# A change to a kernel

A Trainium2 kernel in raw Bass. Each change is traced through the code before it is run; then its result is given, and at the end why.

## The inputs

From the reference program:

~~~python
kernel_name = 'mk_macaron_d1_jaxref_r8_c8e553'
~~~

The reference program's inputs, by name, type and shape:

~~~text
L0_attn_x: float32 [4, 1024, 128]
L0_attn_W_disp: float32 [128, 256]
L0_attn_W_val: float32 [128, 128]
L0_attn_rel_pos_emb: float32 [64, 16]
L0_attn_W_strain: float32 [16, 16]
L0_attn_W_pos: float32 [16, 16]
L0_attn_W_bond: float32 [16, 1]
L0_attn_W_dmg: float32 [16, 16]
L0_attn_b_dmg: float32 [16]
L0_attn_W_dmg_out: float32 [16, 1]
L0_attn_b_dmg_out: float32 [1]
L0_attn_W_cproj: float32 [128, 128]
L0_ffn_rms_w: float32 [128]
L0_ffn_gate_w: float32 [8, 128]
L0_ffn_W1: float32 [8, 128, 512]
L0_ffn_b1: float32 [8, 512]
L0_ffn_W2: float32 [8, 512, 128]
L0_ffn_b2: float32 [8, 128]
~~~

## The kernel

This version passes the check below. Parts that the changes do not touch are left out, as marked.

~~~python
import concourse.bass as bass
from concourse import mybir
from contextlib import ExitStack
def prog(nc, x, W_disp, W_val, rel_pos_emb, W_strain, W_pos, W_bond, W_dmg, b_dmg, W_dmg_out,
         b_dmg_out, W_cproj, rms_w, gate_w, W1, b1, W2, b2, out):
    fp32 = mybir.dt.float32
    i32 = mybir.dt.int32
    u32 = mybir.dt.uint32
    ALU = mybir.AluOpType
    ACT = mybir.ActivationFunctionType
    AX = mybir.AxisListType
    B, T, D = x.shape
    HORIZON, BD = rel_pos_emb.shape
    H = W_disp.shape[1] // BD
    HS = D // H
    P = 128
    TILES = B * T // P
    TB = T // P
    HH = P // BD
    HALVES = H // HH
    BANK = 512
    NB = T // BANK
    OFFS = 16
    GROUPS = HORIZON // OFFS
    PAD = 16
    LTW = GROUPS * T + HORIZON
    KEYS = 64
    BANDW = KEYS + HORIZON
    LN_EPS = 1e-5
    RMS_EPS = 1e-6
    E, _, FF = W1.shape
    FC = FF // P
    UNROLL = 8
    EARLY = TILES - TB
    FIRST = (0, 0, EARLY)
    COUNT = (TILES, EARLY, TB)
# ... lines 37 to 46 stand in the diff
    ctx = ExitStack()
    with ctx:
        def sb(name, shape, dt=fp32):
# ... lines 50 to 52 left out
        def sem(name):
            return ctx.enter_context(nc.semaphore(name))
        def window(first, dims):
            return bass.AP(tensor=first.tensor, offset=first.offset, ap=[first.ap[0]] + dims)
        X = sb("X", [P, TILES, D])
        YT = sb("YT", [P, B * T])
# ... lines 59 to 63 left out
        LTF = [sb("LT0", [P, LTW]), sb("LT1", [P, LTW])]
        LT = [lt[:, 0:GROUPS * T].rearrange("p (g t) -> p g t", g=GROUPS) for lt in LTF]
        R = sb("R", [P, 4 * T + 4 * HH * HORIZON + 2 * 2 * HH * BANDW])
# ... lines 67 to 72 left out
        WT = [R[:, GROUPS * T + i * HH * HORIZON:GROUPS * T + (i + 1) * HH * HORIZON].rearrange(
# ... lines 74 to 78 left out
        LTS_BW = [R[:, i * 2 * HH * BANDW:(i + 1) * 2 * HH * BANDW].rearrange("p (i c) -> p i c", i=2)
# ... lines 80 to 88 left out
        UID = LTF[0][:, 0:TILES * (D + 1)].rearrange("p (n d) -> p n d", d=D + 1)
        U = UID[:, :, 0:D]
        YG = LTF[1][:, 0:TILES * D].rearrange("p (n d) -> p n d", d=D)
# ... lines 92 to 96 left out
        GTAT = (0, 0, 6 * TILES * E)
        GT = [[AF[5][:, GTAT[g] + i * COUNT[g] * E:GTAT[g] + (i + 1) * COUNT[g] * E].rearrange(
            "p (n e) -> p n e", e=E) for i in range(8)] for g in range(3)]
        XS = [AF[4][:, i * (D + 1):(i + 1) * (D + 1)] for i in range(UNROLL)]
# ... lines 101 to 106 left out
        YB = [AF[6][:, (2 + i) * D:(3 + i) * D] for i in range(4)]
        STAT = AF[4][:, 1040:1040 + 6 * TILES].rearrange("p (k n) -> p k n", k=6)
        POS = AF[4][:, 1232:1264].bitcast(u32)
        SCORE = AF[4][:, 1264:1296]
        SMALL = AF[4][:, 1296:1344].rearrange("p (k e) -> p k e", k=6)
        CNTI = AF[4][:, 1344:1352].bitcast(i32)
# ... lines 113 to 120 stand in the diff
        TRI = AF[4][:, 1664:1664 + P]
        COLS = sb("COLS", [P, E + 1 + E * FC])
        B1C = COLS[:, E + 1:E + 1 + E * FC]
        GATEW = sb("GATEW", [P, E])
        IT = sb("IT", [P, 4], i32)
# ... lines 126 to 158 left out
        SP, SD, SB = CT, ACC[0], ACC[1]
        MX = [pb("MX0", BANK), pb("MX1", BANK)]
        XT = [[MX[k][:, 0:P] for k in range(2)], [ACC[0][:, k * BANK:k * BANK + P] for k in range(2)]]
        DOWN = [ACC[1][:, k * BANK:k * BANK + D] for k in range(2)]
        LOGITS = [CT[:, 0:TILES * E], CT[:, 0:EARLY * E], MX[0][:, 0:TB * E]]
        RANKS = [MX[1][:, 0:2 * TILES * E], CT[:, BANK:BANK + 2 * EARLY * E], MX[1][:, 0:2 * TB * E]]
        xs_d = nc.dram_tensor("sorted_tokens", (SORTED[1] * P, D + 1), fp32, kind="Internal").ap()
        ys_d = nc.dram_tensor("expert_outputs", (B * T + UNROLL * P, D), fp32, kind="Internal").ap()
        flat_d = nc.dram_tensor("exponentials", (P, LTW), fp32, kind="Internal").ap()
        band_d = nc.dram_tensor("band", (TB, P, HH * BANDW), fp32, kind="Internal").ap()
        x_loaded = [sem(f"x_loaded{b}") for b in range(B)]
# ... lines 170 to 175 left out
        yt_ready = sem("yt_ready")
        norm_parts = sem("norm_parts")
        norm_moments = sem("norm_moments")
# ... lines 179 to 184 stand in the diff
        gate_logits = sem("gate_logits")
        gate_exp = sem("gate_exp")
        route_steps = sem("route_steps")
# ... lines 188 to 193 left out
        scattered = sem("scattered")
# ... lines 195 to 197 left out
        y_loaded = [sem(f"y_loaded{i}") for i in range(B)]
        x_arrived = [sem(f"x_arrived{i}") for i in range(UNROLL)]
        y_stored = [sem(f"y_stored{i}") for i in range(4)]
# ... lines 201 to 208 left out
        ffn_added = sem("ffn_added")
# ... lines 210 to 223 left out
        b_used = sem("b_used")
# ... lines 225 to 233 left out
        flat_written = sem("flat_written")
        skewed = sem("skewed")
        v_done = sem("v_done")
        v_ready = sem("v_ready")
        den_done = sem("den_done")
        recip_done = sem("recip_done")
        lts_turned = sem("lts_turned")
        wt_ready = sem("wt_ready")
        band_written = [sem(f"band_written{i}") for i in range(4)]
        bw_loaded = [sem(f"bw_loaded{i}") for i in range(2)]
        strips_done = sem("strips_done")
        num_done = sem("num_done")
        o_ready = sem("o_ready")
        cproj_done = sem("cproj_done")
        x_added = sem("x_added")
        out_stored = sem("out_stored")
        def known(u):
            return isinstance(u, int)
# ... lines 252 to 255 left out
        def columns(m, half):
            return slice(max(lag(m), half * BANK), (half + 1) * BANK)
        def later(sem_name, engine, ph, i, c, back):
            if ph > 0 or not isinstance(i, int) or UNROLL * i + c - back >= 0:
                engine.wait_ge(sem_name, ph * SORTED[0] + UNROLL * i + c - back + 1)
        def slots(engine, slot):
            for i in (0, None, LOOPS):
                held = {}
                if i is None:
                    with engine.Fori(1, LOOPS) as i:
                        for c in range(1, UNROLL + 1):
                            slot(i, c, held)
                else:
                    for c in range(1 if i else -2, UNROLL + 1):
                        slot(i, c, held)
        def inside(ph, i, c):
            return not isinstance(i, int) or 0 <= UNROLL * i + c < SORTED[ph]
        def expert_of(engine, ph, i, t, held):
# ... lines 274 to 290 stand in the diff
                        queue.wait_ge(band_written[blk % 4], 32 * (2 * v + blk // 4 + 1))
                    if v == UNITS - 1 and n >= 2:
                        queue.wait_ge(lts_turned, TB * UNITS)
                    elif 4 * v + n - 1 > 0:
                        queue.wait_ge(num_done, 4 * v + n - 1)
                    if v == 0 and n == 0:
# ... lines 297 to 302 stand in the diff
        def _(sp):
            for b in range(B):
                sp.dma_start(X[:, b * TB:(b + 1) * TB, :],
                             x[b].rearrange("(n p) d -> p n d", p=P)).then_inc(x_loaded[b], 16)
                if b == 0:
                    sp.dma_start(ROWS[0:E, :], gate_w).then_inc(rows_loaded, 16)
                    sp.dma_start(ROWS[E:E + 1, :], rms_w.unsqueeze(0)).then_inc(rows_loaded, 16)
# ... lines 310 to 312 left out
            def clear_sorted():
                sp.dma_start(xs_d.rearrange("(g p n) d -> p g (n d)", p=P, n=UNROLL),
                             SPARE.unsqueeze(1).broadcast_to([P, SORTED[1] // UNROLL, UNROLL * (D + 1)])
                             ).then_inc(xs_cleared, 16)
            def load_experts(ph):
                sp.dma_start(W1F[ph].rearrange("p (e f) -> p e f", e=E), W1.rearrange("e d f -> d e f")
                             ).then_inc(ffn_loaded, 16)
                w2 = W2F[ph].rearrange("p (e c d) -> p e c d", e=E, c=FC)
                for e in range(E):
                    sp.dma_start(w2[:, e, :, :], W2[e].rearrange("(c f) d -> f c d", c=FC)).then_inc(ffn_loaded, 16)
# ... lines 323 to 329 left out
            for h in range(HH):
                rows = slice(h * BD, (h + 1) * BD)
# ... lines 332 to 335 left out
                sp.dma_start(BDMG[rows, :], b_dmg.unsqueeze(1)).then_inc(w_loaded, 16)
# ... lines 337 to 340 left out
            sp.wait_ge(dve_const, 4)
            for hh in range(HALVES):
                for h in range(HH):
# ... lines 344 to 368 stand in the diff
                         ).then_inc(band_cleared, 16)
            def skew(v, hh):
                sp.wait_ge(exp_done, v + 1)
                if v > 0:
                    sp.wait_ge(lts_turned, TB * v)
                sp.dma_start(flat_d, LTF[hh][:, :]).then_inc(flat_written, 16)
                sp.wait_ge(flat_written, 16 * (v + 1))
                skewed_rows = bass.AP(tensor=flat_d.tensor, offset=0,
# ... lines 377 to 383 stand in the diff
                skew(v, v % 2)
# ... lines 385 to 396 stand in the diff
                    for b in range(B - 1):
                        if b == 0:
                            for k in range(4):
                                sp.wait_ge(y_stored[k], 16 * (SORTED[0] + EARLY + E) // 4)
# ... lines 401 to 409 stand in the diff
                sp.wait_ge(y_stored[k], 16 * ((SORTED[0] + SORTED[1]) // 4))
            load_outputs(1, B - 1)
            store(B - 1)
            sp.wait_ge(out_stored, 16 * B)
        @block.gpsimd
        def _(pool):
            pool.memset(SPARE, 0.0).then_inc(spare_cleared, 1)
            pool.iota(IT[:, 0:1], [[0, 1]], base=0, channel_multiplier=1).then_inc(pool_const, 1)
            pool.iota(COLI, [[1, 128]], base=0, channel_multiplier=0).then_inc(pool_const, 1)
            pool.iota(COLSI, [[1, 4], [4, 2], [0, 16]], base=0, channel_multiplier=0).then_inc(pool_const, 1)
            pool.iota(COLBI, [[1, 8], [0, 16]], base=0, channel_multiplier=0).then_inc(pool_const, 1)
            pool.iota(CMI, [[1, HORIZON + 48]], base=-48, channel_multiplier=0).then_inc(pool_const, 1)
            pool.wait_ge(spare_cleared, 1)
            pool.iota(SPAREN[:, :, D:D + 1].bitcast(i32), [[P, UNROLL]], base=B * T, channel_multiplier=1
                      ).then_inc(spare_ready, 1)
            def scatter(g):
                if g < 2:
                    pool.wait_ge(norm_ready, 2 * B * g + 1)
                    pool.iota(UID[:, :, D:D + 1].bitcast(i32), [[P, TILES]], base=0, channel_multiplier=1
# ... lines 429 to 432 left out
                for n in range(FIRST[g], FIRST[g] + COUNT[g]):
                    pool.indirect_dma_start(
                        out=xs_d, out_offset=bass.IndirectOffsetOnAxis(POS[:, n:n + 1], 0),
                        in_=UID[:, n, :], in_offset=None).then_inc(scattered, 16)
            def outputs(ph, first, last):
                for t in range(first, last):
                    pool.wait_ge(y_ready, SORTED[0] * ph + t + 1)
                    pool.indirect_dma_start(
                        out=ys_d, out_offset=bass.IndirectOffsetOnAxis(XS[t % UNROLL][:, D:D + 1].bitcast(u32), 0),
# ... lines 442 to 447 stand in the diff
                if not (known(u) and u == 0 and m < 2):
                    pool.wait_ge(d_used, QUADS * u + m - 1)
                lo = lag(m)
# ... lines 451 to 455 left out
                pool.tensor_tensor(DQ[m % 2][:, 0:n, lo:T], one, other, ALU.subtract).then_inc(diff_d, 1)
            for u in (0, 1):
                for m in range(QUADS):
                    difference(u, u, m)
            with pool.Fori(1, B) as b:
                for hh in range(HALVES):
                    for m in range(QUADS):
                        difference(2 * b + hh, hh, m)
            scatter(1)
            outputs(1, 0, SCATTER_LATE)
            scatter(2)
# ... lines 467 to 472 stand in the diff
                    act.wait_ge(gate_logits, B * ph + b - 1)
                if ph == 1 and b == B - 1:
                    for half in range(2):
                        last = act.activation(UT[1][b % 2][:, half * BANK:(half + 1) * BANK], MX[half][:, :], ACT.Copy)
                    last.then_inc(u_evacuated, 1)
                else:
                    act.activation(UT[ph][b % 2], ACC[b % 2][:, :], ACT.Copy).then_inc(u_evacuated, 1)
# ... lines 480 to 482 left out
            def expert(ph, i, c, held):
                if inside(ph, i, c + 2):
                    e = expert_of(act, ph, i, c + 2, held)
                    later(up_done, act, ph, i, c + 2, 2)
                    act.activation(W1C[ph][(c + 2) % 2], W1F[ph][:, bass.ds(e * FF, FF)], ACT.Copy).then_inc(w1_ready, 1)
                if inside(ph, i, c + 1):
# ... lines 489 to 496 stand in the diff
            act.wait_ge(ffn_loaded, 16 * (E + 2))
            slots(act, lambda i, c, held: expert(0, i, c, held))
            act.wait_ge(consts_ready, 1)
# ... lines 500 to 507 stand in the diff
            def gelu_damage(u, m):
                act.wait_ge(diff_d, QUADS * u + m + 1)
                quad = DQ[m % 2][:, 0:3 if m == 0 else 4, lag(m):T]
                act.activation(quad, quad, ACT.Gelu, bias=BDMG[:, :], scale=-1.0 if negated(m) else 1.0
                               ).then_inc(gelu_d, 1)
            def gelu_bond(u, m):
                act.wait_ge(diff_b, QUADS * u + m + 1)
                quad = BQ[m % 2][:, 0:3 if m == 0 else 4, lag(m):T]
                act.activation(quad, quad, ACT.Gelu).then_inc(gelu_b, 1)
            def damage(u, hh, jg):
                act.wait_ge(d_used, QUADS * u + 4 * jg + 4)
                if jg == 0 and not (known(u) and u < 2):
                    act.wait_ge(skewed, SKEWS * (u - 1))
                    act.wait_ge(den_done, 2 * (u - 1))
                act.activation(LT[hh][:, jg, :], SD[:, :], ACT.Tanh, bias=BOUTH[:, :], scale=0.5
                               ).then_inc(tanh_done, 1)
            def exponentials(v, hh):
                act.wait_ge(shifted, 2 * v + 2)
                act.activation(LT[hh][:, :, :], LT[hh][:, :, :], ACT.Exp).then_inc(exp_done, 1)
            def unit(u, hh, v):
                for m in range(QUADS):
# ... lines 529 to 532 left out
                    if m == 2 and v is not None:
                        exponentials(v, 1 - hh)
            unit(0, 0, None)
            unit(1, 1, 0)
# ... lines 537 to 554 stand in the diff
                    gate_exponentials(2)
        @block.vector
        def _(dve):
            dve.memset(WC[:, :, :], 0.0).then_inc(dve_const, 1)
            dve.memset(VF[:, :], 0.0).then_inc(dve_const, 1)
            dve.memset(LTF[0][:, TILES * (D + 1):LTW], 0.0).then_inc(dve_const, 1)
# ... lines 561 to 572 left out
            dve.tensor_copy(COLS[:, :], MX[0][:, 0:E + 1 + E * FC]).then_inc(weights_ready, 1)
# ... lines 574 to 576 left out
            def attention_constants():
# ... lines 578 to 593 left out
                for kind in range(2):
                    for k in range(4):
                        step(dve.tensor_scalar(WSEL[:, kind, k, :], COL[:, 0:32], -8.0 * k, ITF[:, 2:3],
                                               ALU.add, ALU.is_equal))
                        step(dve.tensor_scalar(WSEL[:, kind, k, :], WSEL[:, kind, k, :], WCOL[:, kind:kind + 1],
                                               None, ALU.mult))
                step(dve.tensor_scalar(COLB, COLB, ITF[:, 2:3], None, ALU.is_equal))
                for kind in range(2):
                    step(dve.tensor_tensor(BDW[:, kind, :].rearrange("p (h c) -> p h c", c=BD),
                                           COLB.rearrange("p (h c) -> p h c", c=BD),
                                           WREP[:, kind, :].unsqueeze(1).broadcast_to([P, HH, BD]), ALU.mult))
                dve.tensor_copy(WPOSR, WPOS.unsqueeze(1).broadcast_to([BD, HH, BD])).then_inc(consts_ready, 1)
                dve.wait_ge(pe_const, 2)
                dve.tensor_copy(RELT, MX[0][0:BD, 0:HORIZON]).then_inc(weights_ready, 1)
                dve.wait_ge(pe_const, 3)
                dve.tensor_copy(WDT.rearrange("p h c -> p (h c)"), MX[1][:, 0:HALVES * P]).then_inc(weights_ready, 1)
                dve.wait_ge(pe_const, 4)
# ... lines 611 to 646 stand in the diff
                routed[0] += 1
                dve.wait_ge(route_steps, routed[0])
            def spread(table, n):
                return table.unsqueeze(2).broadcast_to([P, n, E])
            def route_shift(g):
                n, cols = COUNT[g], slice(FIRST[g], FIRST[g] + COUNT[g])
# ... lines 653 to 657 left out
                rstep(dve.tensor_reduce(STAT[:, 0, cols], lg, AX.X, ALU.max))
                dve.tensor_tensor(GT[g][0], lg, spread(STAT[:, 0, cols], n), ALU.subtract).then_inc(gate_shifted, 1)
# ... lines 660 to 667 left out
            def route_score(g):
                cols, gt = slice(FIRST[g], FIRST[g] + COUNT[g]), GT[g]
                dve.wait_ge(gate_exp, g + 1)
                rstep(dve.tensor_reduce(STAT[:, 2, cols], gt[1], AX.X, ALU.add))
                rstep(dve.reciprocal(STAT[:, 3, cols], STAT[:, 2, cols]))
                rstep(dve.tensor_scalar(SCORE[:, cols], STAT[:, 3, cols], 0.5, None, ALU.mult))
# ... lines 674 to 696 left out
            def route_places(g, src, ends):
# ... lines 698 to 700 left out
                rstep(dve.tensor_scalar(SMALL[:, 5, :], SMALL[:, 4, :], float(P), float(ROWS0[g] * P),
                                        ALU.mult, ALU.add))
                rstep(dve.tensor_tensor(gt[7], gt[src], gt[4], ALU.subtract))
                rstep(dve.tensor_tensor(gt[7], gt[7], before, ALU.add))
                rstep(dve.tensor_tensor(gt[7], gt[7], SMALL[:, 5, :].unsqueeze(1).broadcast_to([P, n, E]), ALU.add))
                rstep(dve.tensor_tensor(gt[7], gt[7], gt[3], ALU.mult))
                rstep(dve.tensor_reduce(STAT[:, 0, cols], gt[7], AX.X, ALU.add))
                dve.tensor_copy(POS[:, cols], STAT[:, 0, cols]).then_inc(route_ready, 1)
            def route_experts(g, ends):
                k = COUNT[g] + E
                tiles = slice(ROWS0[g], ROWS0[g] + k)
                marks = MARKS[g].rearrange("p (k e) -> p k e", e=E)
                rstep(dve.tensor_tensor(marks, COL[:, 0:k].unsqueeze(2).broadcast_to([P, k, E]),
                                        ends.unsqueeze(1).broadcast_to([P, k, E]), ALU.is_ge))
                rstep(dve.tensor_reduce(EIDF[:, tiles], marks, AX.X, ALU.add))
                dve.tensor_scalar(EID[:, tiles], EIDF[:, tiles], float(E - 1), None, ALU.min).then_inc(eid_ready, 1)
# ... lines 717 to 728 stand in the diff
                    e = expert_of(dve, ph, i, c + 1, held)
                    later(up_done, dve, ph, i, c + 1, 0)
                    later(silu_done, dve, ph, i, c + 1, 2)
                    dve.tensor_tensor(HB[k].rearrange("p (f t) -> p f t", t=P),
                                      CT[:, k * BANK:(k + 1) * BANK].rearrange("p (f t) -> p f t", t=P),
                                      B1C[:, bass.ds(e * FC, FC)].unsqueeze(2).broadcast_to([P, FC, P]),
                                      ALU.add).then_inc(biased, 1)
                if inside(ph, i, c + 2):
# ... lines 737 to 739 left out
                    dve.tensor_scalar(XST[k], XT[ph][k], COLS[:, E:E + 1], None, ALU.mult).then_inc(xt_ready, 1)
                    if c < UNROLL or ph > 0:
                        expert_of(dve, ph, i, c + 2, held)
                if inside(ph, i, c):
                    k = c % 4
                    e = expert_of(dve, ph, i, c, held)
                    later(down_done, dve, ph, i, c, 0)
# ... lines 747 to 759 stand in the diff
                    dve.wait_ge(diff_d, QUADS * (u - 1))
                at = PAD + half * BANK
                bank = MX[half] if known(u) and u == 0 else MX[1]
                dve.tensor_copy(DNOW[hh][:, at - PAD + 2:at - PAD + 2 + BANK], bank[:, :])
                dve.tensor_copy(DPAD[hh][:, at:at + BANK], bank[:, :]).then_inc(dpad_ready, 1)
# ... lines 765 to 768 left out
            def difference(u, m):
                if not (known(u) and u == 0 and m < 2):
                    dve.wait_ge(b_used, QUADS * u + m - 1)
# ... lines 772 to 779 left out
            def logits(u, hh, jg):
                dve.wait_ge(tanh_done, 4 * u + jg + 1)
                dve.wait_ge(b_used, QUADS * u + 4 * jg + 4)
# ... lines 783 to 790 left out
            def out_rows(v, half):
# ... lines 792 to 794 left out
                dve.tensor_tensor(RD[:, cols], MX[half][:, :], RD[:, cols], ALU.mult).then_inc(o_ready, 1)
            def add_x(v, vb, half):
                dve.wait_ge(cproj_done, 2 * v + half + 1)
                first = vb * TB + half * TB // 2
# ... lines 799 to 801 left out
            def task(m, hh, v, vb, u=None, nxt=False):
                if v is not None:
                    if m == 0:
# ... lines 805 to 811 left out
                        dve.tensor_reduce(SPREAD, M8[:, :, :].unsqueeze(2).unsqueeze(4).broadcast_to(
                            [P, TB, OFFS, HH, 1]), AX.X, ALU.max).then_inc(max_done, 1)
# ... lines 814 to 821 left out
                    if m == 2:
                        dve.wait_ge(v_done, v + 1)
                        if known(v) and v == 0:
                            dve.wait_ge(band_cleared, 16)
                        vals = MX[0][:, :].rearrange("p (n r q e) -> p n r q e", n=TB, r=2, q=4)
# ... lines 827 to 831 left out
                if v is not None:
                    if m in (3, 4):
                        half = m - 3
                        dve.wait_ge(den_done, 2 * v + half + 1)
                        dve.reciprocal(RD[:, half * BANK:(half + 1) * BANK], MX[half][:, :]).then_inc(recip_done, 1)
# ... lines 837 to 845 stand in the diff
                    if m == 12:
                        add_x(v, vb, 0)
# ... lines 848 to 858 left out
            def unit(u, hh, v, vb, v2, vb2, nxt):
                copy_bond(u)
                difference(u, 0)
                if v2 is not None:
                    task(15, 1 - hh, v2, vb2)
                for m in range(1, QUADS):
                    if m % 4 == 1 and m > 1:
                        logits(u, hh, m // 4 - 1)
                    if m == 1 and v is not None:
# ... lines 868 to 898 stand in the diff
            dve.wait_ge(ffn_loaded, 2 * 16 * (E + 2))
            held = {}
            for c in range(-2, SORTED[1] + 1):
                expert(1, 0, c, held)
                for half in range(2):
                    if c == NUMERATORS[half] + 1:
                        out_rows(UNITS - 1, half)
                    if c == ADD_X[half]:
# ... lines 907 to 919 stand in the diff
                if c == ROUTE + 2:
# ... lines 921 to 930 stand in the diff
            pe.wait_ge(rows_loaded, 48)
            pe.transpose(MX[0][:, 0:E + 1 + E * FC], ROWS[:, :], IDENT[0:E + 1 + E * FC, 0:E + 1 + E * FC]).then_inc(pe_const, 1)
            pe.wait_ge(weights_ready, 2)
            def attention_constants():
                pe.wait_ge(consts_ready, 1)
                pe.wait_ge(w_loaded, WL)
                pe.transpose(MX[0][0:BD, 0:HORIZON], REL[:, :], IDENT[0:HORIZON, 0:HORIZON]).then_inc(pe_const, 1)
                for hh in range(HALVES):
                    last = pe.transpose(MX[1][:, hh * P:(hh + 1) * P], WDISP[:, hh * P:(hh + 1) * P], IDENT[:, :])
                last.then_inc(pe_const, 1)
                pe.wait_ge(weights_ready, 4)
                pe.matmul(MX[0][:, 0:HORIZON], WPOSR[:, :, :].rearrange("p h c -> p (h c)"), RELT[:, :],
# ... lines 943 to 950 left out
            def turn(r, b):
                pe.wait_ge(norm_ready, B * r + b + 1)
                for n in range(TB):
                    to = MX[n // 4][:, n % 4 * P:(n % 4 + 1) * P] if (r, b) == (2, B - 1) else \
                        ACC[b % 2][:, n * P:(n + 1) * P]
                    last = pe.transpose(to, U[:, b * TB + n, :], IDENT[:, :])
                last.then_inc(u_transposed, 1)
            def gate_matmuls(ph, b, g):
                pe.wait_ge(u_evacuated, B * ph + b + 1)
                for n in range(TB):
                    at = (b * TB + n - FIRST[g]) * E
                    last = pe.matmul(LOGITS[g][:, at:at + E], UT[ph][b % 2][:, n * P:(n + 1) * P], GATEW[:, :],
                                     start=True, stop=True)
                last.then_inc(gate_logits, 1)
            def gate(ph, b):
                if b >= 2:
                    pe.wait_ge(u_evacuated, B * ph + b - 1)
                turn(2 * ph, b)
                gate_matmuls(ph, b, ph)
# ... lines 970 to 975 left out
            def expert(ph, i, c, held):
# ... lines 977 to 985 left out
                if inside(ph, i, c + 2):
                    k = (c + 2) % 2
                    pe.wait_ge(x_arrived[(c + 2) % UNROLL],
                               16 * ((SORTED[0] // UNROLL) * ph + i + (c + 2) // UNROLL + 1))
                    later(xt_ready, pe, ph, i, c + 2, 2)
                    pe.transpose(XT[ph][k], XS[(c + 2) % UNROLL][:, 0:D], IDENT[:, :]).then_inc(x_turned, 1)
# ... lines 992 to 1017 left out
            def bond(u, b, hh):
                if not (known(u) and u == 0):
                    pe.wait_ge(diff_b, QUADS * u)
# ... lines 1021 to 1037 left out
            def reduce_damage(u, m):
                if m % 4 == 0 and not (known(u) and u == 0 and m == 0):
                    pe.wait_ge(tanh_done, 4 * u + m // 4)
                pe.wait_ge(gelu_d, QUADS * u + m + 1)
                reduce(m, 1, DQ[m % 2], SD).then_inc(d_used, 1)
            def reduce_bond(u, m):
                if m % 4 == 0 and not (known(u) and u == 0 and m == 0):
                    pe.wait_ge(logits_ready, 4 * u + m // 4)
                pe.wait_ge(gelu_b, QUADS * u + m + 1)
# ... lines 1047 to 1050 left out
                reduce(m, 0, BQ[m % 2], SB).then_inc(b_used, 1)
# ... lines 1052 to 1067 left out
            def values(v, vb, hh):
# ... lines 1069 to 1071 left out
                last.then_inc(v_done, 1)
# ... lines 1073 to 1082 left out
            def numerators(v, c):
                pe.wait_ge(bw_loaded[c % 2], 16 * (2 * v + c // 2 + 1))
                bands = LTS_BW[c - 2].rearrange("p i (h c) -> p i h c", h=HH) if v == UNITS - 1 and c >= 2 else \
                    BW[c % 2]
                def strip(i, z, r, q, bank, at, first, width, start):
                    blk = 2 * c + i
# ... lines 1089 to 1094 left out
                for n, z in enumerate((0, 1) if c % 2 == 0 else (1, 0)):
                    if n:
                        pe.wait_ge(strips_done, 4 * v + c + 1)
                    for i in range(2):
                        blk = 2 * c + i
# ... lines 1100 to 1118 left out
            def piece(m, hh, v, vb, u=None, nxt=None):
# ... lines 1120 to 1154 left out
                if 6 <= m <= 9 and some:
                    if m == 6:
                        pe.wait_ge(skewed, SKEWS * (v + 1))
                    for blk in (2 * (m - 6), 2 * (m - 6) + 1):
                        if blk >= 2:
                            pe.wait_ge(wt_ready, TB * v + blk - 1)
                        elif lead:
                            pe.wait_ge(max_part, 8 * u + blk + 1)
                        else:
                            pe.wait_ge(recip_done, 2 * v + blk + 1)
                        turn_skewed(v, blk)
                if m == 10 and lead:
                    if some:
                        pe.wait_ge(wt_ready, TB * v + TB)
# ... lines 1169 to 1172 left out
                if m == 11 and some:
                    if lead:
                        pe.wait_ge(max_part, 8 * u + 4)
                    else:
                        pe.wait_ge(wt_ready, TB * v + TB)
# ... lines 1178 to 1198 left out
            def unit(u, hh, v, vb, nxt):
                for m in range(QUADS):
                    if m == QUADS - 1 and nxt is not None:
                        bond(u + 1, nxt, 1 - hh)
                    reduce_damage(u, m)
                    piece(m, hh, v, vb, u, nxt)
                    reduce_bond(u, m)
            for half in range(2):
                damage_half(0, 0, 0, half)
            bond(0, 0, 0)
            pe.wait_ge(g0_ready, 2)
# ... lines 1210 to 1221 stand in the diff
            pe.wait_ge(ffn_loaded, 2 * 16 * (E + 2))
            held = {}
            for c in range(-2, SORTED[1] + 1):
                if c == EARLY + E:
                    pe.wait_ge(eid_ready, 3)
                expert(1, 0, c, held)
                for half in range(2):
                    if c == NUMERATORS[half]:
                        numerators(UNITS - 1, 2 * half)
                        numerators(UNITS - 1, 2 * half + 1)
                    if c == CPROJ[half]:
                        cproj(UNITS - 1, 1, half)
                if c == TURN:
                    turn(2, B - 1)
                if c == GATE:
# ... lines 1237 to 1259 left out
~~~

## The check

Each version is built for the chip and then run in the instruction-level simulator with its race detector on. The run must end, and the outputs must be finite and agree with the reference within bounds. A version can fail by a data race, a semaphore race, a deadlock, NaN or inf, wrong values, a read of memory that it has not written, or a refusal by the build. The simulator fills memory that was never written with NaN and refuses most reads of bytes that still belong to an earlier tile.

## Change 1, to the kernel above

~~~diff
--- before.py
+++ after.py
@@ -37,10 +37,11 @@
     SORTED = (TILES + E, TILES + 2 * E)
     ROWS0 = (0, 0, EARLY + E)
     LOOPS = SORTED[0] // UNROLL - 1
-    NUMERATORS, CPROJ = (6, 10), (8, 12)
-    ADD_X, TURN, GATE, SHIFT, RANK, ROUTE = (9, 13), 16, 17, 18, 20, 21
-    SCATTER_LATE = 27
-    ADD_EARLY = 43
+    NUMERATORS, CPROJ = (7, 11), (9, 13)
+    ADD_X, TURN, GATE, SHIFT, RANK, ROUTE = (10, 14), 17, 18, 19, 20, 21
+    SCATTER_LATE = 25
+    ADD_EARLY = 38
+    NORMS = (((0, 1), (2, 3)), ((0,), (1, 2, 3)), ((0, 1, 2), (3,)))
     UNITS = 2 * B
     QUADS = 16
     SKEWS = 16
@@ -113,8 +114,10 @@
         EIDF = AF[4][:, 1352:1400]
         EID = AF[4][:, 1400:1448].bitcast(i32)
         PARTS = AF[4][:, 1448:1496].rearrange("p (n k) -> p n k", k=6)
-        MOMENTS = AF[4][:, 1496:1512].rearrange("p (n k) -> p n k", k=2)
-        ARG, ROOT, STEP = (AF[4][:, 1512 + 8 * k:1520 + 8 * k] for k in range(3))
+        STEP = AF[4][:, 1448:1496]
+        ARG = AF[4][:, 1496:1528]
+        MOMENTS = AF[4][:, 1920:1984].rearrange("p (n k) -> p n k", k=2)
+        ROOT, BIAS = AF[4][:, 1984:2016], AF[4][:, 2016:2048]
         MARKS = [AF[2][:, 0:SORTED[0] * E], AF[5][:, GTAT[2]:GTAT[2] + (EARLY + E) * E],
                  AF[4][:, 1792:1792 + (TB + E) * E]]
         ONES = AF[4][:, 1536:1536 + P]
@@ -179,6 +182,9 @@
         norm_args = sem("norm_args")
         norm_roots = sem("norm_roots")
         norm_newton = sem("norm_newton")
+        norm_biased = sem("norm_biased")
+        late_scaled = sem("late_scaled")
+        late_added = sem("late_added")
         norm_ready = sem("norm_ready")
         u_transposed = sem("u_transposed")
         u_evacuated = sem("u_evacuated")
@@ -274,17 +280,22 @@
             if t not in held:
                 held[t] = engine.value_load(EID[0:1, bass.ds(UNROLL * i + t, 1)], min_val=0, max_val=E - 1)
             return held[t]
+        def norm_group(r, g):
+            return sum(len(groups) for groups in NORMS[0:r]) + g + 1
+        def wt_slot(v, n):
+            return YT[:, (n - 4) * BANK:(n - 3) * BANK].rearrange("p (h j) -> p h j", h=HH) \
+                if v == UNITS - 1 and n >= 4 else WT[n % 4]
         def band_slot(v, n):
             return LTS_BW[n - 2] if v == UNITS - 1 and n >= 2 else BWF[n % 2]
-        def bands(queue, v):
-            for op in ("w0", "w1", "w2", "w3", "r0", "w4", "w5", "r1", "w6", "w7", "r2", "r3"):
+        def bands(queue, v, ops=("w0", "w1", "w2", "w3", "r0", "w4", "w5", "r1", "w6", "w7", "r2", "r3")):
+            for op in ops:
                 n = int(op[1])
                 if op[0] == "w":
                     queue.wait_ge(wt_ready, TB * v + n + 1)
                     for z in range(P // KEYS):
                         to = bass.AP(tensor=band_d.tensor, offset=(n * P + z * KEYS) * HH * BANDW,
                                      ap=[[HH * BANDW + 1, KEYS], [BANDW, HH], [1, HORIZON]])
-                        queue.dma_start(to, WT[n % 4][z * KEYS:(z + 1) * KEYS, :, :]
+                        queue.dma_start(to, wt_slot(v, n)[z * KEYS:(z + 1) * KEYS, :, :]
                                      ).then_inc(band_written[n % 4], 16)
                 else:
                     for blk in (2 * n, 2 * n + 1):
@@ -297,6 +308,9 @@
                         queue.wait_ge(xs_cleared, 32)
                     queue.dma_start(band_slot(v, n), band_d[2 * n:2 * n + 2].rearrange("i s c -> s i c")
                                  ).then_inc(bw_loaded[n % 2], 16)
+        def load_tile(queue, ph, i, c):
+            queue.dma_start(XS[c], xs_d[bass.ds((UNROLL * i + c) * P, P), :] if ph == 0 else
+                            xs_d[(UNROLL * i + c) * P:(UNROLL * i + c + 1) * P, :]).then_inc(x_arrived[c], 16)
         block = ctx.enter_context(nc.Block())
         WL = 16 * (1 + 5 * HH + 4 + 2 * HH)
         @block.sync
@@ -344,25 +358,24 @@
                     row = 32 * (h % 4) + 16 * (h // 4)
                     first = (hh * HH + h) * HS
                     sp.dma_start(WC[row:row + HS, hh, :], W_cproj[first:first + HS, :]).then_inc(w_loaded, 16)
-            def load_tile(ph, i, c):
-                sp.dma_start(XS[c], xs_d[bass.ds((UNROLL * i + c) * P, P), :] if ph == 0 else
-                             xs_d[(UNROLL * i + c) * P:(UNROLL * i + c + 1) * P, :]).then_inc(x_arrived[c], 16)
             def load_outputs(ph, b):
                 sp.dma_start(YG[:, b * TB:(b + 1) * TB, :],
                              ys_d[b * T:(b + 1) * T, :].rearrange("(n p) d -> p n d", p=P)).then_inc(y_loaded[b], 16)
             def sorted_tiles():
                 sp.wait_ge(scattered, 16 * TILES)
                 for c in range(UNROLL):
-                    load_tile(0, 0, c)
+                    load_tile(sp, 0, 0, c)
                 with sp.Fori(0, LOOPS) as i:
                     for c in range(UNROLL):
                         sp.wait_ge(y_stored[c % 4], 16 * (2 * i + c // 4 + 1))
-                        load_tile(0, i + 1, c)
+                        load_tile(sp, 0, i + 1, c)
                 for k in range(4):
                     sp.wait_ge(y_stored[k], 16 * (SORTED[0] // 4))
                 for b in range(B):
                     load_outputs(0, b)
             sorted_tiles()
+            for b in range(B):
+                sp.wait_ge(y_loaded[b], 16)
             clear_sorted()
             sp.dma_start(band_d.rearrange("n s c -> s n c"),
                          VF[:, 0:HH * BANDW].unsqueeze(1).broadcast_to([P, TB, HH * BANDW])
@@ -377,7 +390,7 @@
                                       ap=[[HH * LTW + 1, OFFS], [LTW, HH], [T + OFFS, GROUPS], [1, T]])
                 sp.dma_start(LTS, skewed_rows).then_inc(skewed, 16)
             def store(b):
-                sp.wait_ge(ffn_added, B + b + 1)
+                sp.wait_ge(ffn_added, b + 2)
                 sp.dma_start(out[b].rearrange("(n p) d -> p n d", p=P),
                              X[:, b * TB:(b + 1) * TB, :]).then_inc(out_stored, 16)
             for v in range(UNITS - 1):
@@ -385,12 +398,15 @@
                 bands(sp, v)
             sp.wait_ge(d_used, QUADS * UNITS)
             load_experts(1)
-            skew(UNITS - 1, 1)
-            sp.wait_ge(v_done, UNITS)
             sp.wait_ge(diff_d, QUADS * UNITS)
             load_biases(1)
-            sp.wait_ge(scattered, 16 * (TILES + EARLY))
-            for n in range(SORTED[1]):
+            skew(UNITS - 1, 1)
+            bands(sp, UNITS - 1, ("w0", "w1", "w2", "w3", "w4", "w5", "w6", "w7", "r0", "r1"))
+            for n in range(UNROLL, SORTED[1]):
+                if n == UNROLL + 2:
+                    bands(sp, UNITS - 1, ("r2",))
+                if n == UNROLL + 4:
+                    bands(sp, UNITS - 1, ("r3",))
                 if n == EARLY + E:
                     sp.wait_ge(scattered, 16 * 2 * TILES)
                 if n == SORTED[1] - UNROLL:
@@ -401,9 +417,8 @@
                             sp.wait_ge(den_done, 2 * UNITS)
                             sp.wait_ge(flat_written, 16 * UNITS)
                         load_outputs(1, b)
-                if n >= UNROLL:
-                    sp.wait_ge(y_stored[n % 4], 16 * ((SORTED[0] + n - UNROLL) // 4 + 1))
-                load_tile(1, n // UNROLL, n % UNROLL)
+                sp.wait_ge(y_stored[n % 4], 16 * ((SORTED[0] + n - UNROLL) // 4 + 1))
+                load_tile(sp, 1, n // UNROLL, n % UNROLL)
             for b in range(B - 1):
                 store(b)
             for k in range(4):
@@ -442,6 +457,13 @@
                         in_=YB[t % 4], in_offset=None).then_inc(y_stored[t % 4], 16)
             scatter(0)
             outputs(0, 0, SORTED[0])
+            for b in range(1, B):
+                pool.wait_ge(y_loaded[b], 16)
+                tiles = slice(b * TB, (b + 1) * TB)
+                pool.tensor_tensor(YG[:, tiles, :], YG[:, tiles, :], SCORE[:, tiles].unsqueeze(2).broadcast_to(
+                    [P, TB, D]), ALU.mult).then_inc(late_scaled, 1)
+                pool.wait_ge(late_scaled, b)
+                pool.tensor_tensor(X[:, tiles, :], X[:, tiles, :], YG[:, tiles, :], ALU.add).then_inc(late_added, 1)
             def difference(u, hh, m):
                 if m == 0:
                     pool.wait_ge(dpad_ready, 2 * u + 2)
@@ -467,6 +489,12 @@
             outputs(1, SCATTER_LATE, SORTED[1])
         @block.scalar
         def _(act):
+            def apply_norm(r, b):
+                act.wait_ge(norm_biased, norm_group(r, [b in batches for batches in NORMS[r]].index(True)))
+                for n in range(b * TB, (b + 1) * TB):
+                    last = act.activation(U[:, n, :], X[:, n, :], ACT.Identity, bias=BIAS[:, n:n + 1],
+                                          scale=ROOT[:, n:n + 1])
+                last.then_inc(norm_ready, 1)
             def evacuate(ph, b):
                 act.wait_ge(u_transposed, 2 * B * ph + b + 1)
                 if b >= 2:
@@ -489,8 +517,11 @@
                     later(biased, act, ph, i, c + 1, 0)
                     later(down_done, act, ph, i, c + 1, 2)
                     act.activation(HS_[ph][(c + 1) % 2], HB[(c + 1) % 2], ACT.Silu).then_inc(silu_done, 1)
-            for b in range(B):
-                evacuate(0, b)
+            for batches in NORMS[0]:
+                for b in batches:
+                    apply_norm(0, b)
+                for b in batches:
+                    evacuate(0, b)
             gate_exponentials(0)
             act.wait_ge(eid_ready, 1)
             act.wait_ge(weights_ready, 6)
@@ -500,8 +531,11 @@
             def tokens(b):
                 act.wait_ge(u_transposed, B + b + 1)
                 act.activation(YT[:, b * T:(b + 1) * T], ACC[b % 2][:, :], ACT.Copy).then_inc(yt_ready, 1)
-            for b in range(B):
-                tokens(b)
+            for batches in NORMS[1]:
+                for b in batches:
+                    apply_norm(1, b)
+                for b in batches:
+                    tokens(b)
             act.wait_ge(weights_ready, 6)
             act.activation(G0[:, 0:1], BDMG[:, :], ACT.Gelu).then_inc(g0_ready, 1)
             act.activation(G0[:, 1:2], PCOL[:, HORIZON - 1:HORIZON], ACT.Gelu).then_inc(g0_ready, 1)
@@ -537,18 +571,24 @@
             with act.Fori(1, B) as b:
                 for hh in range(HALVES):
                     unit(2 * b + hh, hh, 2 * b + hh - 1)
-            exponentials(UNITS - 1, 1)
+            for b in range(B - 1):
+                apply_norm(2, b)
             for b in range(B - 1):
                 evacuate(1, b)
+            exponentials(UNITS - 1, 1)
             gate_exponentials(1)
-            bands(act, UNITS - 1)
             act.wait_ge(eid_ready, 2)
+            act.wait_ge(scattered, 16 * (TILES + EARLY))
+            for c in range(UNROLL):
+                load_tile(act, 1, 0, c)
             act.wait_ge(ffn_loaded, 2 * 16 * (E + 2))
             held = {}
             for c in range(-2, SORTED[1] + 1):
                 if c == EARLY + E - 2:
                     act.wait_ge(eid_ready, 3)
                 expert(1, 0, c, held)
+                if c == TURN - 1:
+                    apply_norm(2, B - 1)
                 if c == TURN:
                     evacuate(1, B - 1)
                 if c == SHIFT:
@@ -611,36 +651,39 @@
                 dve.tensor_copy(PCOL[:, :], MX[0][:, 0:HORIZON]).then_inc(weights_ready, 1)
                 dve.wait_ge(pe_const, 5)
                 dve.tensor_copy(F[:, :, :, :].rearrange("p h k c -> p (h k c)"), MX[1][:, :]).then_inc(weights_ready, 1)
-            def norm(r, b, rms):
+            def moments(r, b):
                 n = B * r + b + 1
                 for t in range(TB):
                     last = dve.bn_stats(PARTS[:, t, :], X[:, b * TB + t, :])
                 last.then_inc(norm_parts, 1)
                 dve.wait_ge(norm_parts, n)
                 for t in range(TB):
-                    last = dve.bn_aggr(MOMENTS[:, t, :], PARTS[:, t, :])
+                    last = dve.bn_aggr(MOMENTS[:, b * TB + t, :], PARTS[:, t, :])
                 last.then_inc(norm_moments, 1)
                 dve.wait_ge(norm_moments, n)
+            def roots(r, g, rms):
+                n = norm_group(r, g)
+                first, last = NORMS[r][g][0] * TB, (NORMS[r][g][-1] + 1) * TB
+                arg, root, bias = (x[:, first:last] for x in (ARG, ROOT, BIAS))
+                step_ = STEP[:, 0:last - first]
                 slope, base = (1.0 + RMS_EPS, RMS_EPS * LN_EPS) if rms else (1.0, LN_EPS)
-                dve.tensor_scalar(ARG, MOMENTS[:, :, 1], slope, base, ALU.mult, ALU.add).then_inc(norm_args, 1)
+                dve.tensor_scalar(arg, MOMENTS[:, first:last, 1], slope, base, ALU.mult, ALU.add).then_inc(norm_args, 1)
                 dve.wait_ge(norm_args, n)
-                bits = ROOT.bitcast(i32)
-                dve.tensor_scalar(bits, ARG.bitcast(i32), 1, None, ALU.logical_shift_right).then_inc(norm_roots, 1)
+                bits = root.bitcast(i32)
+                dve.tensor_scalar(bits, arg.bitcast(i32), 1, None, ALU.logical_shift_right).then_inc(norm_roots, 1)
                 dve.wait_ge(norm_roots, 2 * n - 1)
                 dve.tensor_scalar(bits, bits, -1.0, float(0x5f3759df), ALU.mult, ALU.add).then_inc(norm_roots, 1)
                 dve.wait_ge(norm_roots, 2 * n)
                 k = 9 * (n - 1)
                 for i in range(3):
-                    dve.tensor_tensor(STEP, ROOT, ROOT, ALU.mult).then_inc(norm_newton, 1)
+                    dve.tensor_tensor(step_, root, root, ALU.mult).then_inc(norm_newton, 1)
                     dve.wait_ge(norm_newton, k + 3 * i + 1)
-                    dve.scalar_tensor_tensor(STEP, STEP, -0.5, ARG, ALU.mult, ALU.mult).then_inc(norm_newton, 1)
+                    dve.scalar_tensor_tensor(step_, step_, -0.5, arg, ALU.mult, ALU.mult).then_inc(norm_newton, 1)
                     dve.wait_ge(norm_newton, k + 3 * i + 2)
-                    dve.scalar_tensor_tensor(ROOT, STEP, 1.5, ROOT, ALU.add, ALU.mult).then_inc(norm_newton, 1)
+                    dve.scalar_tensor_tensor(root, step_, 1.5, root, ALU.add, ALU.mult).then_inc(norm_newton, 1)
                     dve.wait_ge(norm_newton, k + 3 * i + 3)
-                for t in range(TB):
-                    last = dve.tensor_scalar(U[:, b * TB + t, :], X[:, b * TB + t, :], MOMENTS[:, t, 0:1],
-                                             ROOT[:, t:t + 1], ALU.subtract, ALU.mult)
-                last.then_inc(norm_ready, 1)
+                dve.scalar_tensor_tensor(bias, MOMENTS[:, first:last, 0], -1.0, root, ALU.mult, ALU.mult
+                                         ).then_inc(norm_biased, 1)
             routed = [0]
             def rstep(ins):
                 ins.then_inc(route_steps, 1)
@@ -717,12 +760,14 @@
                 dve.wait_ge(eid_ready, g + 1)
             def route(g):
                 route_shift(g)
+                if g == 1:
+                    task(2, 0, UNITS - 1, B - 1)
                 route_pick(g)
-                route_score(g)
                 src = route_sums(g)
                 ends = route_ends(g, src)
                 route_places(g, src, ends)
                 route_experts(g, ends)
+                route_score(g)
             def expert(ph, i, c, held):
                 if inside(ph, i, c + 1):
                     k = (c + 1) % 2
@@ -747,13 +792,14 @@
                     if ph > 0 or not isinstance(i, int) or UNROLL * i + c - 4 >= 0:
                         dve.wait_ge(y_stored[k], 16 * ((SORTED[0] // 4) * ph + 2 * i + c // 4))
                     dve.tensor_tensor(YB[k], DOWN[c % 2], B2S[ph][:, bass.ds(e * D, D)], ALU.add).then_inc(y_ready, 1)
-            def add_outputs(ph, b):
-                dve.wait_ge(y_loaded[b], 16 * (ph + 1))
-                for n in range(b * TB, (b + 1) * TB):
-                    last = dve.scalar_tensor_tensor(X[:, n, :], YG[:, n, :], SCORE[:, n:n + 1], X[:, n, :],
-                                                    ALU.mult, ALU.add)
-                last.then_inc(ffn_added, 1)
-                dve.wait_ge(ffn_added, B * ph + b + 1)
+            def add_outputs(ph, first, last):
+                for n in range(first, last):
+                    if n % TB == 0:
+                        dve.wait_ge(y_loaded[n // TB], 16 * (ph + 1))
+                    added = dve.scalar_tensor_tensor(X[:, n, :], YG[:, n, :], SCORE[:, n:n + 1], X[:, n, :],
+                                                     ALU.mult, ALU.add)
+                    if n % TB == TB - 1:
+                        added.then_inc(ffn_added, 1)
             def copy_damage(u, hh, half):
                 dve.wait_ge(damage_proj_done, 2 * u + half + 1)
                 if not (known(u) and u < 2):
@@ -837,9 +883,9 @@
                     if 6 <= m <= 9:
                         for blk in (2 * (m - 6), 2 * (m - 6) + 1):
                             dve.wait_ge(lts_turned, TB * v + blk + 1)
-                            if not (known(v) and v == 0 and blk < 4):
+                            if not (known(v) and (v == 0 and blk < 4 or v == UNITS - 1 and blk >= 4)):
                                 dve.wait_ge(band_written[blk % 4], 32 * (2 * v + blk // 4))
-                            dve.tensor_copy(WT[blk % 4], MX[blk % 2][:, :].rearrange("p (j h) -> p h j", h=HH)
+                            dve.tensor_copy(wt_slot(v, blk), MX[blk % 2][:, :].rearrange("p (j h) -> p h j", h=HH)
                                             ).then_inc(wt_ready, 1)
                     if m == 11:
                         out_rows(v, 0)
@@ -868,31 +914,38 @@
                         logits(v, 1 - hh, 3)
                     difference(u, m)
                     task(m - 1, hh, v, vb, u, nxt)
-            for b in range(B):
-                dve.wait_ge(x_loaded[b], 16)
-                norm(0, b, True)
+            for g, batches in enumerate(NORMS[0]):
+                for b in batches:
+                    dve.wait_ge(x_loaded[b], 16)
+                    moments(0, b)
+                roots(0, g, True)
             route(0)
             attention_constants()
             dve.wait_ge(ffn_loaded, 16 * (E + 2))
             slots(dve, lambda i, c, held: expert(0, i, c, held))
-            for b in range(B):
-                add_outputs(0, b)
-                norm(1, b, False)
+            add_outputs(0, 0, TB)
+            dve.wait_ge(ffn_added, 1)
+            moments(1, 0)
+            roots(1, 0, False)
+            for b in range(1, B):
+                dve.wait_ge(late_added, b)
+                moments(1, b)
+            roots(1, 1, False)
             for half in range(2):
                 copy_damage(0, 0, half)
             for u in range(UNITS):
                 v = u - 1 if u > 0 else None
                 v2 = u - 2 if u > 1 else None
                 unit(u, u % 2, v, (u - 1) // 2, v2, (u - 2) // 2, u < UNITS - 1)
+            dve.wait_ge(b_used, QUADS * UNITS - 1)
+            for b in range(B - 1):
+                moments(2, b)
+            dve.wait_ge(flat_written, 16 * (UNITS - 1))
+            roots(2, 0, True)
             task(15, 1, UNITS - 2, B - 1)
             logits(UNITS - 1, 1, 3)
             for m in (0, 1):
                 task(m, 0, UNITS - 1, B - 1)
-            dve.wait_ge(flat_written, 16 * (UNITS - 1))
-            for b in range(B - 1):
-                norm(2, b, True)
-                if b == 0:
-                    task(2, 0, UNITS - 1, B - 1)
             route(1)
             for m in range(3, 10):
                 task(m, 0, UNITS - 1, B - 1)
@@ -907,13 +960,14 @@
                         add_x(UNITS - 1, B - 1, half)
                 if c == ADD_X[1]:
                     dve.wait_ge(x_added, 2 * UNITS)
-                    norm(2, B - 1, True)
+                    moments(2, B - 1)
+                if c == ADD_X[1] + 1:
+                    roots(2, 1, True)
                 if c == SHIFT:
                     route_shift(2)
                 if c == SHIFT + 1:
                     route_pick(2)
                 if c == ROUTE:
-                    route_score(2)
                     src = route_sums(2)
                 if c == ROUTE + 1:
                     ends = route_ends(2, src)
@@ -921,10 +975,10 @@
                     route_places(2, src, ends)
                 if c == ROUTE + 3:
                     route_experts(2, ends)
-                if c == ADD_EARLY:
-                    for b in range(B - 1):
-                        add_outputs(1, b)
-            add_outputs(1, B - 1)
+                    route_score(2)
+                if c >= ADD_EARLY:
+                    add_outputs(1, min(EARLY, 3 * (c - ADD_EARLY)), min(EARLY, 3 * (c - ADD_EARLY) + 3))
+            add_outputs(1, EARLY, TILES)
         @block.tensor
         def _(pe):
             pe.wait_ge(consts_ffn, 1)
@@ -1210,12 +1264,17 @@
             for u in range(UNITS):
                 v = u - 1 if u > 0 else None
                 unit(u, u % 2, v, (u - 1) // 2, (u + 1) // 2 if u < UNITS - 1 else None)
-            for m in range(5):
-                piece(m, 0, UNITS - 1, B - 1)
-            for b in range(B - 1):
-                gate(1, b)
+            piece(0, 0, UNITS - 1, B - 1)
+            for b in (0, 1):
+                turn(2, b)
+            piece(1, 0, UNITS - 1, B - 1)
+            gate_matmuls(1, 0, 1)
+            turn(2, 2)
+            for b in (1, 2):
+                gate_matmuls(1, b, 1)
+            piece(2, 0, UNITS - 1, B - 1)
             ranks(1)
-            for m in range(5, 10):
+            for m in range(3, 10):
                 piece(m, 0, UNITS - 1, B - 1)
             pe.wait_ge(wt_ready, TB * UNITS)
             pe.wait_ge(eid_ready, 2)
~~~

### Trace

1. The hunks in order.
 - Constants: the late-phase slots move (`NUMERATORS` 7, 11; `SCATTER_LATE` 25; `ADD_EARLY` 38), and `NORMS` groups batches.
 - AF[4]: `STEP` shares `PARTS`; `ARG`, `MOMENTS`, `ROOT` widen to all tiles, and `BIAS` is new.
 - New semaphores `norm_biased`, `late_scaled`, `late_added`.
 - `wt_slot` sends blocks 4 to 7 of the last unit to `YT`; `bands` takes an op list; `load_tile` takes a queue.
 - Sync: waits `y_loaded`, loses the `v_done` wait, issues the last unit's bands, loads tiles from 8.
 - Pool: scales and adds batches 1 to 3 of phase 0.
 - Scalar: applies the norm and loads the first eight tiles.
 - Vector: norm split into `moments` and `roots`; `route_score` last; `add_outputs` by tile.
 - Tensor: the last unit's pieces and gate interleave.

2. Sizes. `EIDF` has 48 columns = `TILES + 2 * E`; with TILES = 32 and E = 8, TB = 8 and B = 4. `MOMENTS` 1920:1984 is 32 x 2; `ROOT` and `BIAS` are 32 each, ending at 2048. `MARKS[2]` is 1792 + 16 * 8 = 1920, which just touches. `ARG` ends at 1528, below `ONES` at 1536. `STEP` needs at most 24 of 48 columns. `GT[0]` in AF[5] also reaches 8 * 256 = 2048, so a width of 2048 is plausible; the declaration of `AF` is left out.

3. Does `STEP` destroy live `PARTS`? `roots` follows `dve.wait_ge(norm_moments, n)`, so aggregation has finished. The next `moments` follows the wait on the last Newton step, which is the last reader of `STEP`. No clash.

4. Semaphore numbers. `norm_group` gives 1, 2 / 3, 4 / 5, 6. `norm_roots` reaches 2n and `norm_newton` 9n. `norm_parts` and `norm_moments` run 1 to 12 in code order, because (2, 3) comes last. Scalar waits `norm_biased` for its group before reading X, `ROOT` and `BIAS`. The bias is -mean * root, and Identity computes root * x + bias: the old value.

5. Phase 0, first norm. Scalar applies batches 0 and 1, evacuates both, then 2 and 3. `evacuate(0, 2)` waits `gate_logits` 1, which Tensor raises after evacuation 1. No cycle. In round 1 the groups are (0) and (1, 2, 3), with `turn` reading U after `norm_ready`. The Tensor lines between those turns are left out.

6. Pool's new adds: for b = 1, 2, 3 it waits `y_loaded[b]` 16, multiplies YG in place, waits `late_scaled` b, adds into X and raises `late_added`. The Trainium skill's GPSIMD page warns that consecutive Pool instructions are no barrier between cores; the wait covers the YG read after write. Is SCORE ready? `y_loaded` follows `y_stored`, which follows `y_ready`, issued by Vector after `route(0)`. Vector itself touches only batch 0 and waits `late_added` b before `moments(1, b)`. `ffn_added` is 1 in phase 0 and 2 to 5 in phase 1; `store(b)` waits b + 2, so the last wait is 5. Counts agree.

7. Round 2 starts early: `dve.wait_ge(b_used, QUADS * UNITS - 1)` is 127, the reduction of m = 14, the last in `BQ[0]`. Whether AF[4] lies in `BQ[0]` is left out, but 127 fits only that half. X of batches 0 to 2 was added before later differences, whose chain reaches `b_used`. U overwrites `LTF[0]`: `roots(2, 0)` waits `flat_written` 112, and Vector consumed `den_done` of unit 6 before that. Both readers of `LTF[0]` are finished when `norm_biased` 5 appears.

8. `turn(2, 1)` writes `ACC[1]`, which is `SB`. Vector reads `SB` in `logits(UNITS - 1, 1, 3)`, now after `roots(2, 0)`. Can Tensor overtake? `piece(0, ...)` precedes the turns. Vector's task 0 comes after those logits and raises `max_done`; if piece 0 consumes it, the turn is ordered. The lines of `piece` are left out, so this is not fully visible. `turn(2, 0)` writes `SD`, whose last Tanh precedes `apply_norm` on Scalar.

9. Cycle check at the end of attention. Scalar: apply 0 to 2, evacuate 0 to 2, exponentials (needs `shifted` 16), gate exponentials. Tensor: piece 0, turns 0 and 1, piece 1, gate 0, turn 2, gates 1 and 2, piece 2, ranks. `evacuate(1, 2)` waits `gate_logits` 5, raised by gate 0. Vector's `route_shift(1)` needs gate 2, then task 2 needs `v_done`, then the pick feeds ranks. This closes unless piece 1 needs the exponentials; denominators are consumed by tasks 3 and 4, so that is unlikely.

10. `route_score` after `route_experts`: it still reads `gt[1]`. Could sums or pick overwrite it? Printed users are gt[0], [3], [4], [7] and `src`; the rest is left out. In phase 0, `eid_ready` comes earlier than the score, but Scalar also waits `weights_ready` 6, after `route(0)`. For g = 1 Scalar may write `W1C[1]` after `eid_ready` 2; its place is left out, and `GT[1]` fills AF[5] 0:1536. For g = 2 the score at c = 24 precedes its use in the final `add_outputs`.

11. `wt_slot`: blocks 4 to 7 use YT 0:2048, batches 0 and 1, whose values were consumed units ago. Four distinct 512-column slots need no reuse wait, so skipping `band_written` is consistent. `band_written` still counts two increments per block.

12. The removed `v_done` wait: tile loads stay behind it, on Sync through `wt_ready` and on Scalar through `eid_ready` 2, both after task 2. `load_biases(1)` alone moves ahead; its target is left out, while `diff_d` is kept.

13. Sync loop. r0 and r1 wait `num_done` 27 and 28, all of unit 6. n = 8 waits `y_stored[0]` 16 * 11, tile 0. r2 comes at n = 10 and r3 at n = 12, after tile 3; numerators 2 and 3 need them at c = 11. n = 32 waits the late scatter, which Pool issues after tiles 0 to 24; `route_ready` comes at c = 23, tile 32 is turned at c = 30. No cycle.

14. Late slots: moments at 14, roots 15, apply 16, turn 17, gate 18, shift 19, ranks 20, sums 21. Each producer precedes its consumer. At c = 38 Vector waits `y_loaded`, for which Sync needs tiles up to 31 stored; those are already produced. Three tiles a step reach 24 at c = 45, before the loop ends at 48.

15. Weighing: every printed count and order agrees. Riskiest is the `SB` overwrite by `turn(2, 1)`, which rests on `piece(0, 0, UNITS - 1, B - 1)` placed before it; next come `gt[1]` kept longer and the lost `v_done`. If one fails, a data race is likeliest. The forecast is a pass.

Verdict before the run: it passes the check (chance of passing: 67 in 100).

### Result

The version failed with a semaphore race.

~~~text
SemaphoreRace: SP (I-611) waits for semaphore $192 band_written0 >= 480, which can be met by SP (I-586) (incremented it to 464), SP (I-587) (incremented it to 480) and also by SP (I-598) (incremented it to 496), SP (I-599) (incremented it to 512): on hardware the wait may pass after either.
~~~

## Trying a fix

The message names SP's wait on `band_written0` for 480. With `UNITS` 8, unit 7 starts from 448: the two halves of `w0` bring 464 and 480, those of `w4` 496 and 512, since both use `band_written[n % 4]`. `r0` waits for `32 * (2 * 7 + 1)` = 480. The new op list issues `w4` to `w7` before `r0` and `r1`, so increments spread over the DMA engines can mix; `w4` is ordered after neither that wait nor `w0`. Blocks 1, 2 and 3 repeat it. The skipped Vector wait for blocks 4 to 7 no longer separates them. A repair must put the 480 waits before the reuse. Moving `r0` before `w4` and `r1` before `w6` does this with the existing counts, and also lets `r2` and `r3`, through their 512 waits, follow the earlier reads that share `bw_loaded`.

~~~diff
--- before.py
+++ after.py
@@ -402,5 +402,5 @@
             load_biases(1)
             skew(UNITS - 1, 1)
-            bands(sp, UNITS - 1, ("w0", "w1", "w2", "w3", "w4", "w5", "w6", "w7", "r0", "r1"))
+            bands(sp, UNITS - 1, ("w0", "w1", "w2", "w3", "r0", "w4", "w5", "r1", "w6", "w7"))
             for n in range(UNROLL, SORTED[1]):
                 if n == UNROLL + 2:
~~~

SP passes the 480 waits for blocks 0 and 1 before `w4` and `w5`, and those for blocks 2 and 3 before `w6` and `w7`, so no uncounted increment can satisfy them. All totals stay the same, and `wt_slot` and the delayed `r2` and `r3` remain. The early reads still need only `num_done` 27 and 28 from unit 6, so no cycle is seen. The remaining risk is a hidden fault in the left-out `piece` lines or in the buffer that `route_score` reads late. Chance of passing: 73 in 100.

The patched version passed the check.

The run confirms that the order w0 to w3, r0, w4, w5, r1, w6, w7 removes the race; the patched version was not run on a chip. It cures the fault. It gives up issuing w4 to w7 ahead of the first reads, while `wt_slot`, the late `r2` and `r3` and SP's queue stay. "A repair must put the 480 waits before the reuse" is too strict: restoring Vector's wait for blocks 4 to 7 would order w4 to w7 after the increments that the 480 waits count; no run tried it.

## Why change 1 failed

The rule that decides: an increment that a wait did not count, but that could fill its count instead, is harmless only when it is ordered after that wait, or after the increments that the wait counted. The Trainium skill's page on DMA gives the hardware reason: engines finish independently, so two DMAs in flight on one semaphore can fill the count before the first has landed. A chip could therefore read stale `band_d` rows in r0 (not run). Before the change both orders held: the queue passed r0's wait before issuing w4, and Vector's own wait held back `wt_ready` for block 4.

The trace in hindsight. Step 11 went wrong. It closed on "Four distinct 512-column slots need no reuse wait, so skipping `band_written` is consistent. `band_written` still counts two increments per block." The slot argument is right for the buffer. But the skipped wait also ordered w4 behind w0 on their common semaphore, and the step never asked which blocks share one or what r0's threshold is.

Step 13 then took r0 and r1 and gave only their `num_done` values 27 and 28, passing over `queue.wait_ge(band_written[blk % 4], 32 * (2 * v + blk // 4 + 1))`. Running the printed op list against that line would have shown the fault; the patched version changes nothing but that list.

Step 15's "every printed count and order agrees" falls with it. The places it ranked as risky, the `SB` overwrite, `gt[1]` and the lost `v_done`, are not what the check reported, and the patched version passed with all three left as they were.

To carry over. When a change reorders DMAs or removes a buffer-reuse wait, list every increment of each shared completion semaphore that can be in flight at each wait. A wait for less than their full total is not proof that the earlier DMA has landed, unless the later increments are ordered after those that the wait counts.
